# A change to a kernel

A Trainium2 kernel in raw Bass. Each change is traced through the code before it is run; then its result is given, and at the end why.

## The inputs

From the reference program:

~~~python
kernel_name = 'mk_perceiver_d2_seqx_r8_c82c2b'
~~~

The reference program's inputs, by name, type and shape:

~~~text
x: float32 [128, 32, 128]
ctx_768: float32 [128, 257, 96]
L0_xattn_Wq: float32 [128, 1024]
L0_xattn_Wk: float32 [96, 1024]
L0_xattn_Wv: float32 [96, 1024]
L0_xattn_Wo: float32 [1024, 128]
L0_xattn_bo: float32 [128]
L0_attn_Wq: float32 [128, 16, 64]
L0_attn_Wk: float32 [128, 16, 64]
L0_attn_Wv: float32 [128, 16, 64]
L0_attn_Wo: float32 [16, 64, 128]
L0_attn_proj: float32 [64, 64]
L0_attn_W1: float32 [128, 512]
L0_attn_b1: float32 [512]
L0_attn_W2: float32 [512, 128]
L0_attn_b2: float32 [128]
L0_attn_ln1_g: float32 [128]
L0_attn_ln1_b: float32 [128]
L0_attn_ln2_g: float32 [128]
L0_attn_ln2_b: float32 [128]
L0_ffn_gate_w: float32 [8, 128]
L0_ffn_w1: float32 [8, 128, 128]
L0_ffn_b1: float32 [8, 128]
L0_ffn_w2: float32 [8, 128, 128]
L0_ffn_b2: float32 [8, 128]
L0_ffn_w3: float32 [8, 128, 128]
L0_ffn_b3: float32 [8, 128]
L0_ffn_sw1: float32 [256, 128]
L0_ffn_sw2: float32 [256, 128]
L0_ffn_sw3: float32 [128, 256]
L1_xattn_q_w: float32 [128, 128]
L1_xattn_q_b: float32 [128]
L1_xattn_kv_w: float32 [96, 256]
L1_xattn_kv_b: float32 [256]
L1_xattn_proj_w: float32 [128, 128]
L1_xattn_proj_b: float32 [128]
L1_attn_Wq: float32 [128, 128]
L1_attn_Wk: float32 [128, 128]
L1_attn_Wv: float32 [128, 128]
L1_attn_Wo: float32 [128, 128]
L1_attn_bo: float32 [128]
L1_ffn_gate_w: float32 [32, 128]
L1_ffn_expert_gate: float32 [32, 64, 128]
L1_ffn_expert_up: float32 [32, 64, 128]
L1_ffn_expert_down: float32 [32, 128, 64]
L1_ffn_shared_gate_w: float32 [64, 128]
L1_ffn_shared_up_w: float32 [64, 128]
L1_ffn_shared_down_w: float32 [128, 64]
~~~

## The kernel

This version passes the check below. Parts that the changes do not touch are left out, as marked.

~~~python
from contextlib import ExitStack
import numpy as np
import concourse.bass as bass
from concourse import mybir
F32 = mybir.dt.float32
F32R = mybir.dt.float32r
ACT = mybir.ActivationFunctionType
ALU = mybir.AluOpType
AX = mybir.AxisListType
B, N, D = 128, 32, 128
P = 128
T = B * N // P
SEQ = P // N
C, CA = 96, 97
NK = 257
H = 16
HG = 4
NQ = 3
DH0 = 64
# ... lines 20 to 23 left out
FF = 512
E0, E1 = 8, 32
# ... lines 26 to 42 stand in the diff
        sb = lambda n, s: ctx.enter_context(nc.sbuf_tensor(n, s, F32))
        self.x = sb("x", [P, T, D])
        self.stats = sb("stats", [P, T, 6])
        self.mean = sb("mean", [P, T])
        self.half = sb("half", [P, 5, T])
# ... lines 48 to 50 left out
        self.ident = sb("ident", [P, P])
        self.sems = []
        self.ps = ctx.enter_context(nc.psum_tensor("ps", [P, 8, 512], F32))
    def sem(self, name):
        self.sems.append(self.nc.alloc_semaphore(name))
        return self.sems[-1]
    def clear_sems(self):
# ... lines 58 to 69 stand in the diff
    nc.vector.tensor_tensor(h[:, 0, :], col(1), col(4), ALU.add)
    nc.vector.tensor_tensor(h[:, 1, :], col(1), col(4), ALU.subtract)
    nc.vector.tensor_tensor(h[:, 2, :], col(2), col(5), ALU.add).then_inc(ln, 1)
# ... lines 73 to 75 left out
    nc.vector.tensor_scalar(h[:, 4, :], h[:, 2, :], 1.0 / D, eps, ALU.mult, ALU.add).then_inc(ln, 1)
    dve.wait_ge(ln, 2)
    nc.vector.scalar_tensor_tensor(k.var_eps[:, :], h[:, 3, :], 0.25, h[:, 4, :], ALU.mult, ALU.add).then_inc(ln, 1)
# ... lines 79 to 84 left out
def normalise(nc, k, out, t):
    return nc.vector.tensor_scalar(out, at(k.x, t), k.mean[:, bass.ds(t, 1)], k.rstd[:, bass.ds(t, 1)],
                                   ALU.subtract, ALU.mult)
def split(nc, dve, hi, lo, src, count, n):
    nc.vector.tensor_copy(hi, src).then_inc(count, 1)
    dve.wait_ge(count, n + 1)
# ... lines 91 to 95 left out
def stage_xattn(nc, k, w, ctx_q, ctx_k, ctx_l, last_mask, scratch, next_loads, x_dram, ident):
    name = "l0"
# ... lines 98 to 140 stand in the diff
            tile(0, 0, 1, first=True)
            with eng.Fori(0, (T - 4) // 2) as i:
# ... lines 143 to 148 left out
        def _(sp):
            def load_q(t, j):
# ... lines 151 to 178 stand in the diff
                    sp.dma_start(last_w[row:row + HG, :, :],
                                 scratch.rearrange("(t b) (g h d) -> b h g t d", b=SEQ, g=HG, h=HG)[b, h4]
                                 ).then_inc(lw_in, 16)
            for dst, src in next_loads:
                sp.dma_start(dst[:], src).then_inc(next_in, 16)
            with sp.Fori(1, T // 2) as i:
                for j in range(2):
                    sp.wait_ge(s_mm, 4 * (2 * i + j) - 4)
                    load_q(2 * i + j, j)
                    sp.wait_ge(o_mm, 4 * (2 * i + j) - 4)
                    load_k(2 * i + j, j)
            sp.wait_ge(next_in, 16 * len(next_loads))
        @block.tensor
# ... lines 192 to 201 stand in the diff
                pe.wait_ge(qk_in, 32)
                for h in range(H):
                    c, r = h // 2, 64 * (h % 2)
# ... lines 205 to 233 stand in the diff
                    if c == NQ - 1 and last_chunk is not None:
                        pe.wait_ge(q_sb, last_chunk)
                    for hg in range(HG):
                        r = N * hg
# ... lines 238 to 341 stand in the diff
                    nc.vector.tensor_reduce(nmax[:, par, 2 * half:2 * half + 2],
                                            ps[:, S_B + 2 * half:S_B + 2 * half + 2, 0:NK], AX.X, ALU.max,
                                            negate=True).then_inc(nm_ok, 1)
# ... lines 345 to 393 stand in the diff
                    nc.vector.nop(nofuse=True)
                nc.vector.bn_stats(at(k.stats, t), at(k.x, t)).then_inc(counted, 1)
# ... lines 396 to 402 stand in the diff
            for par in range(2):
                values(par)
            maxima(0, 0)
            dve.wait_ge(made, 4)
# ... lines 407 to 449 stand in the diff
                    for g in range(2):
                        made_a = ps[:, 2 * par + g, :].rearrange("p (r c n) -> p c r n", r=2, c=2)
                        to = A2[:, n, par:HG:2, 2 * N * g:2 * N * g + 2 * N].rearrange("p c (r m) -> p c r m", r=2)
                        last = nc.scalar.mul(to, made_a[:, :, :, N * n:N * n + N], scale)
# ... lines 454 to 478 stand in the diff
                nc.gpsimd.tensor_tensor(last_bd[:, j, :, :], last_pT[:, None, :].to_broadcast([P, SEQ, N]),
# ... lines 480 to 491 stand in the diff
    sizes = {"ka": [CA, D], "va": [CA, D], "wq": [P, D], "wo": [P, D], "hm4": [P, HG], "head_mask": [P, H], "qb": [P, 1]}
    sb = lambda n, size: ctx.enter_context(nc.sbuf_tensor(f"l1_{n}", size, F32))
    bufs = {n: sb(n, size) for n, size in sizes.items()}
    bufs["ctxl"], bufs["last_m"], bufs["ctxT"] = sb("ctxl", [CA, B]), sb("last_m", [P, SEQ]), sb("ctxT", [CA, 3, SEQ * NK])
# ... lines 496 to 498 left out
def stage_heads(nc, k, w, bufs, ctx_t, scratch, next_loads):
    name = "l1"
    with ExitStack() as ctx:
        sb = lambda n, s: ctx.enter_context(nc.sbuf_tensor(f"{name}_{n}", s, F32))
        sem = lambda n: k.sem(f"{name}_{n}")
        ps = k.ps
        scale = DH1 ** -0.5
        ka, va, wq, wo, hm4, hm, qb, ctxl, last_m, ctxT = [bufs[n] for n in (
# ... lines 507 to 510 left out
        W = sb("W", [B, H, D])
        made, v_ok, masked, w_sb = sem("made"), sem("v_ok"), sem("masked"), sem("w_sb")
        K_W, V_AT = NK - 1, NK
        kv = sb("kv", [P, 2, SEQ, 2 * NK])
        xn, xnT, qT = sb("xn", [P, D]), sb("xnT", [P, P]), sb("qT", [P, P])
        shift = sb("shift", [P, T])
        qbd = sb("qbd", [P, 2, SEQ, HG, N])
        probs = sb("probs", [P, SEQ, HG, NK])
        nmax, den, rden = sb("nmax", [P, SEQ, HG]), sb("den", [P, SEQ, HG]), sb("rden", [P, SEQ, HG])
        pT = sb("pT", [P, 2, 2, HG * P])
        last_p = sb("last_p", [P, 2, N])
        last_pT = sb("last_pT", [P, N])
        last_bd = sb("last_bd", [P, SEQ, N])
        last_w = sb("last_w", [P, T, D])
        oT = sb("oT", [P, 2, HG, SEQ, N])
        S_B, T_B, KV_B, O_B = 0, 4, 6, 7
        X_AT, Q_AT, OUT_AT = 0, P, 2 * P
        ln, sh_ok, xn_ok, xt_mm, xt_sb = sem("ln"), sem("sh_ok"), sem("xn_ok"), sem("xt_mm"), sem("xt_sb")
        q_mm, q_sb, qbd_ok, kl_ok = sem("q_mm"), sem("q_sb"), sem("qbd_ok"), sem("kl_ok")
        kv_mm, kv_sb, s_mm, nm_ok, exp_ok = sem("kv_mm"), sem("kv_sb"), sem("s_mm"), sem("nm_ok"), sem("exp_ok")
        rd_ok, norm_ok, lp_ok = sem("rd_ok"), sem("norm_ok"), sem("lp_ok")
        t_mm, pt_ok, o_mm, o_sb = sem("t_mm"), sem("pt_ok"), sem("o_mm"), sem("o_sb")
        lt_ok, last_ok, out_mm, x_ok = sem("lt_ok"), sem("last_ok"), sem("out_mm"), sem("x_ok")
        cleared, lp_set, w_out, lw_in, next_in = sem("cleared"), sem("lp_set"), sem("w_out"), sem("lw_in"), sem("next_in")
# ... lines 535 to 572 left out
            def turn_x(t):
                pe.wait_ge(xn_ok, t + 1)
                nc.tensor.transpose(ps[:, T_B, X_AT:X_AT + P], xn[:, :], k.ident[:, :]).then_inc(xt_mm, 1)
            def queries(t):
                pe.wait_ge(xt_sb, t + 1)
                nc.tensor.matmul(ps[:, T_B, Q_AT:Q_AT + P], wq[:, :], xnT[:, :], start=True, stop=True).then_inc(q_mm, 1)
# ... lines 579 to 687 left out
            def maxima(v, b, half):
                dve.wait_ge(s_mm, v + 1)
                nc.vector.tensor_reduce(nmax[:, b, 2 * half:2 * half + 2],
                                        ps[:, S_B + 2 * half:S_B + 2 * half + 2, 0:NK], AX.X, ALU.max,
                                        negate=True).then_inc(nm_ok, 1)
# ... lines 693 to 695 left out
            def moved(v, b):
                for kt in range(2):
                    dve.wait_ge(t_mm, 2 * v + kt + 1)
                    nc.vector.tensor_copy(pT[:, b % 2, kt, :], ps[:, T_B + kt, :]).then_inc(pt_ok, 1)
# ... lines 700 to 702 left out
            def residual(t):
                dve.wait_ge(out_mm, t + 1)
                xt = at(k.x, t)
                nc.vector.tensor_tensor(xt, ps[:, T_B, OUT_AT:OUT_AT + D], xt, ALU.add).then_inc(x_ok, 1)
            def count(t):
                dve.wait_ge(x_ok, t + 1)
                nc.vector.nop(nofuse=True)
                nc.vector.bn_stats(at(k.stats, t), at(k.x, t))
# ... lines 711 to 755 left out
            def normal(t):
                nc.scalar.activation(xn[:, :], at(k.x, t), ACT.Identity, bias=shift[:, bass.ds(t, 1)],
                                     scale=k.rstd[:, bass.ds(t, 1)]).then_inc(xn_ok, 1)
            def turned(t):
                act.wait_ge(xt_mm, t + 1)
                nc.scalar.copy(xnT[:, :], ps[:, T_B, X_AT:X_AT + P]).then_inc(xt_sb, 1)
# ... lines 762 to 765 left out
            def exps(v, b, half):
                act.wait_ge(nm_ok, 2 * v + half + 1)
                for hg in (2 * half, 2 * half + 1):
                    nc.scalar.activation(probs[:, b, hg, :], ps[:, S_B + hg, 0:NK], ACT.Exp,
                                         bias=nmax[:, b, hg:hg + 1], accum_out=den[:, b, hg:hg + 1]
                                         ).then_inc(exp_ok, 1)
# ... lines 772 to 849 left out
def performer_weights(nc, ctx, w):
# ... lines 851 to 854 left out
    bufs = {n: ctx.enter_context(nc.sbuf_tensor(f"enc_{n}", size, F32)) for n, size in sizes.items()}
    return bufs, [(bufs[n], w[n]) for n in sizes]
def stage_performer(nc, k, bufs, kept):
    dn = float(DH0) ** -0.25
    with ExitStack() as ctx:
        sb = lambda n, s: ctx.enter_context(nc.sbuf_tensor(f"enc_{n}", s, F32))
        ps = k.ps
# ... lines 862 to 864 left out
        w1, w2, b1, rows = [bufs[n] for n in ("w1", "w2", "b1", "rows")]
        with ExitStack() as att:
            sb = lambda n, s: att.enter_context(nc.sbuf_tensor(f"enc_{n}", s, F32))
            sbr = lambda n, s: att.enter_context(nc.sbuf_tensor(f"enc_{n}", s, F32R))
# ... lines 869 to 881 left out
            pr, pT = sb("pr", [P, H, N]), sb("pT", [P, H, N])
# ... lines 883 to 1114 left out
                def turned(g):
                    act.wait_ge(xt_mm, g + 1)
                    if g > 1:
                        act.wait_ge(xl_ok, g - 1)
                    nc.scalar.copy(xf[:, g % 2, :], ps[:, X_B + g % 2, :]).then_inc(xf_ok, 1)
# ... lines 1120 to 1172 left out
                def residual(t, j):
                    dve.wait_ge(xr_ok, t + 1)
                    dve.wait_ge(wo_mm, t + 1)
                    nc.vector.tensor_tensor(at(res, t), ps[:, BD, 0:D], xr[:, j, :], ALU.add).then_inc(res_ok, 1)
                def count(t):
                    dve.wait_ge(res_ok, t + 1)
                    nc.vector.nop(nofuse=True)
                    nc.vector.bn_stats(at(k.stats, t), at(res, t))
# ... lines 1181 to 1329 left out
                def normal(g, j):
                    for n in range(PART):
                        t = PART * g + n
                        nc.vector.tensor_scalar(n4[:, j, n, :], at(res, t), k.mean[:, bass.ds(t, 1)],
                                                k.rstd[:, bass.ds(t, 1)], ALU.subtract, ALU.mult).then_inc(n_ok, 1)
# ... lines 1335 to 1379 left out
                def turned(g, j):
                    act.wait_ge(tr_mm, g + 1)
                    nc.scalar.copy(nT[:, j, :], ps[:, T_B + j, :]).then_inc(tr_ok, 1)
# ... lines 1383 to 1480 left out
    xn, xnT = sb("xn_r", [P, 2, D]), sb("xnT_r", [P, 2, P])
    xn_ok, xt_mm, xt_sb, lg_mm = sem("xn_ok_r"), sem("xt_mm_r"), sem("xt_sb_r"), sem("lg_mm")
    ps = k.ps
# ... lines 1484 to 1509 left out
        sb = lambda n, s: ctx.enter_context(nc.sbuf_tensor(f"m0_{n}", s, F32))
        sbr = lambda n, s: ctx.enter_context(nc.sbuf_tensor(f"m0_{n}", s, F32R))
        sem = lambda n: k.sem(f"m0_{n}")
        ps = k.ps
# ... lines 1514 to 1518 left out
        wide, bias = sbr("wide", [P, 4, ED]), sbr("bias", [P, 3, ED])
        one, ones = sb("one", [P, P]), sbr("ones", [P, P])
        xs, xt, rt = sbr("xs", [P, T, 2, P]), sbr("xt", [P, 2, 2, P]), sbr("rt", [P, 2, P])
# ... lines 1522 to 1528 left out
        z, hT, g3, pr = sb("z", [P, ED]), sb("hT", [P, ED]), sb("g3", [P, ED]), sb("pr", [P, ED])
        half, quarter, y = sb("half", [P, 4 * D]), sb("quarter", [P, 2 * D]), sb("y", [P, D])
        sa, sh = sb("sa", [P, 2 * P]), sb("sh", [P, 2 * P])
        (g_in, w_in, ln, sh_set, xv_ok, xa_ok, xt_mm, xf_ok, xh_ok, xl_ok, lg_mm, st, ex_ok, rp_mm, rp_ok, rk, gain_ok) = [
            sem(n) for n in ("g_in w_in ln sh_set xv_ok xa_ok xt_mm xf_ok xh_ok xl_ok lg_mm st ex_ok rp_mm rp_ok rk "
                             "gain_ok").split()]
# ... lines 1535 to 1540 left out
        next_in, row_ok = sem("next_in"), sem("row_ok")
        H1, X3, HT, UP, ZO = 0, 2, 4, 6, 7
        X_B, L_B, R_B = 0, 2, 4
# ... lines 1544 to 1546 left out
        both = lambda pair: ps[:, pair:pair + 2, :].rearrange("p a b -> p (a b)")
# ... lines 1548 to 1666 left out
            def turned(g):
                act.wait_ge(xt_mm, g + 1)
                nc.scalar.copy(xf[:, 4 * g:4 * g + 4, :], four(X_B + g % 2)).then_inc(xf_ok, 1)
# ... lines 1670 to 1705 left out
            def normal(g):
                if g > 1:
                    dve.wait_ge(xt_mm, g - 1)
                for n in (0, 1):
                    last = normalise(nc, k, xn4[:, g % 2, n, :], 4 * g + n)
                last.then_inc(xv_ok, 1)
# ... lines 1712 to 1743 left out
            def count(t):
                dve.wait_ge(sum_ok, t + 1)
                nc.vector.nop(nofuse=True)
                nc.vector.bn_stats(at(k.stats, t), at(k.x, t))
# ... lines 1748 to 1886 left out
        sb = lambda n, s: ctx.enter_context(nc.sbuf_tensor(f"al_{n}", s, F32))
        sem = lambda n: k.sem(f"al_{n}")
        ps = k.ps
        wq, wk, wv, wo, bo, alibi, hm4 = bufs
        wide, raw = moe["wide"], (moe["wg"], moe["wu"])
        HALF = wide.shape[-1] // 2
        next_in, wh_ok = sem("next_in"), sem("wh_ok")
# ... lines 1894 to 1896 left out
        xn, xnT = sb("xn", [P, D]), sb("xnT", [P, 2, P])
# ... lines 1898 to 1900 left out
        e, pT = sb("e", [P, H, N]), sb("pT", [P, 2, H, N])
# ... lines 1902 to 1908 left out
        S_B, KQ_B, V_B, O_B, X_B = 0, 4, 5, 6, 7
# ... lines 1910 to 2000 left out
            def normal(t):
                nc.scalar.activation(xn[:, :], at(k.x, t), ACT.Identity, bias=shift[:, bass.ds(t, 1)],
                                     scale=k.rstd[:, bass.ds(t, 1)]).then_inc(xn_ok, 1)
# ... lines 2004 to 2048 left out
            def residual(t):
                dve.wait_ge(bo_ok, t + 1)
                dve.wait_ge(wo_mm, t + 1)
                xt = at(k.x, t)
                nc.vector.tensor_tensor(xt, ps[:, X_B, W_AT:W_AT + D], xt, ALU.add).then_inc(x_ok, 1)
# ... lines 2054 to 2057 left out
            def count(t):
                dve.wait_ge(x_ok, t + 2)
                nc.vector.nop(nofuse=True)
                nc.vector.bn_stats(at(k.stats, t), at(k.x, t))
# ... lines 2062 to 2099 left out
def stage_moe1(nc, k, bufs, out_dram, comb_d):
    NX, NG, NCH, RANK_OPS = E1 + 1, T // 4, E1 // 2 + 1, 14
    NV, TURN_AT, LAG = NG * NCH, 10, 2
    BLOCKS = [(0, 2), (2, 6), (6, 12), (12, NCH)]
    with ExitStack() as ctx:
        sb = lambda n, s: ctx.enter_context(nc.sbuf_tensor(f"m1_{n}", s, F32))
        sbr = lambda n, s: ctx.enter_context(nc.sbuf_tensor(f"m1_{n}", s, F32R))
        sem = lambda n: k.sem(f"m1_{n}")
        ps = k.ps
        wd, wide, gate, lower = [bufs[n] for n in ("wd", "wide", "gate", "lower")]
        xs = sbr("xs", [P, T, 2, P])
# ... lines 2111 to 2119 left out
        (ln, sh_ok, xv_ok, xa_ok, xt_mm, xf_ok, xh_ok, xl_ok, lg_mm, sg_sc, ones_ok, rk) = [sem(n) for n in (
            "ln sh_ok xv_ok xa_ok xt_mm xf_ok xh_ok xl_ok lg_mm sg_sc ones_ok rk").split()]
        (g_mm, u_mm, sg_ok, hh_ok, h_ok, dn_mm, cb_ok, ct_mm, ct_ok, ct_out, x_ok, stored) = [sem(n) for n in (
            "g_mm u_mm sg_ok hh_ok h_ok dn_mm cb_ok ct_mm ct_ok ct_out x_ok stored").split()]
        back = [sem(f"back{n}") for n in range(len(BLOCKS))]
        GU_B, CT_B, ACC = 0, 4, 6
        X_B, L_B, FIRST_B = 0, 2, 5
# ... lines 2127 to 2237 left out
            def turned(g):
                act.wait_ge(xt_mm, g + 1)
                nc.scalar.copy(turned_in(g), four(X_B + g % 2)).then_inc(xf_ok, 1)
# ... lines 2241 to 2274 left out
            def normal(g):
                if g > 1:
                    dve.wait_ge(xt_mm, g - 1)
                for n in (0, 1):
                    last = normalise(nc, k, xn4[:, g % 2, n, :], 4 * g + n)
                last.then_inc(xv_ok, 1)
# ... lines 2281 to 2378 left out
        def _(pool):
# ... lines 2380 to 2382 left out
            def weigh(v, g, c):
                rows, n = rows_of(c), block_of(c)
# ... lines 2385 to 2389 left out
                nc.gpsimd.tensor_tensor(h, h, cb[0:rows, c, :], ALU.mult).then_inc(h_ok, 1)
# ... lines 2391 to 2394 left out
def program(nc, d, out, scratch, kept, combined):
    with ExitStack() as ctx:
        k = Core(nc, ctx)
# ... lines 2398 to 2404 stand in the diff
            heads, heads_loads = heads_weights(nc, layer1, {n[3:]: a for n, a in d.items() if n.startswith("a1_")},
# ... lines 2406 to 2412 left out
def layout(v):
    f = np.float32
    rows = lambda a, n=P: np.broadcast_to(np.asarray(a), (n, np.asarray(a).shape[-1]))
    x = np.asarray(v["x"]).reshape(B * N, D)
    c = np.asarray(v["ctx_768"])
# ... lines 2418 to 2435 stand in the diff
    d["a1_wo"] = np.asarray(v["L1_xattn_proj_w"])
# ... lines 2437 to 2475 left out
    both = lambda e, sh: np.concatenate([np.asarray(v[e]).reshape(E1 * I1, D), np.asarray(v[sh])]).T
# ... lines 2477 to 2492 left out
    scratch = nc.dram_tensor("scratch", (B, H * D), F32, kind="Internal").ap()
# ... lines 2494 to 2498 left out
~~~

## The check

Each version is built for the chip and then run in the instruction-level simulator with its race detector on. The run must end, and the outputs must be finite and agree with the reference within bounds. A version can fail by a data race, a semaphore race, a deadlock, NaN or inf, wrong values, a read of memory that it has not written, or a refusal by the build. The simulator fills memory that was never written with NaN and refuses most reads of bytes that still belong to an earlier tile.

## Change 1, to the kernel above

~~~diff
--- before.py
+++ after.py
@@ -26,17 +26,6 @@
 I1 = 64
 def at(ap, t):
     return ap[:, bass.ds(t, 1), :].rearrange("p t n -> p (t n)")
-class Chain:
-    def __init__(self, eng, sem, per_tile):
-        self.eng, self.sem, self.per, self.base, self.n = eng, sem, per_tile, 0, 0
-    def tile(self, t):
-        self.base, self.n = t * self.per, 0
-    def done(self, ins):
-        self.n += 1
-        ins.then_inc(self.sem, 1)
-        self.eng.wait_ge(self.sem, self.base + self.n)
-    def end(self):
-        assert self.n == self.per, (self.n, self.per)
 class Core:
     def __init__(self, nc, ctx):
         self.nc = nc
@@ -58,12 +47,6 @@
         self.nc.clear_and_free_semaphores(self.sems)
         self.nc.all_engine_barrier()
         self.sems = []
-def add_to_x_and_count(nc, k, chain, t, psum, bias, xs=None):
-    xt = at(k.x, t)
-    chain.done(nc.vector.tensor_tensor(xt, psum, xt, ALU.add))
-    chain.done(nc.vector.tensor_tensor(xt, xt, bias, ALU.add))
-    nc.vector.nop(nofuse=True)
-    return nc.vector.bn_stats(at(k.stats, t), xt)
 def rstd_dve(nc, k, dve, ln, eps):
     col = lambda n: k.stats[:, :, n:n + 1].rearrange("p t o -> p (t o)")
     h = k.half
@@ -98,43 +81,51 @@
     with ExitStack() as ctx:
         sb = lambda n, s: ctx.enter_context(nc.sbuf_tensor(f"{name}_{n}", s, F32))
         sem = lambda n: k.sem(f"{name}_{n}")
+        ps = k.ps
+        scale = DH0 ** -0.5
+        NB = 8
         A2 = sb("A2", [P, NQ, HG, P])
-        U2 = sb("U2", [P, NQ * HG, D])
-        bo = sb("bo", [P, D])
-        W = sb("W", [B, H, D])
-        w_in = sem("w_in")
-        ps = k.ps
-        made, a_sb, ua_sb, uv_sb = sem("made"), sem("a_sb"), sem("ua_sb"), sem("uv_sb")
-        wa_sb, wv_sb, u2a_sb, u2v_sb = sem("wa_sb"), sem("wv_sb"), sem("u2a_sb"), sem("u2v_sb")
-        U = sb("U", [CA, H, D])
+        U2 = sb("U2", [P, NQ, HG, D])
+        KW = SEQ * NB * C
+        early = sb("early", [P, H // 2 * (2 * D + 2 * CA)])
+        half_h = lambda at_n, n: early[:, at_n:at_n + H // 2 * n].rearrange("p (c n) -> p c n", c=H // 2)
+        wqT, wo = half_h(0, D), half_h(H // 2 * D, D)
+        wkT, wvT = half_h(H * D, CA), half_h(H * D + H // 2 * CA, CA)
+        late = sb("late", [P, 2 * H * D])
+        W = late[:, 0:H * D].rearrange("p (h d) -> p h d", h=H)
+        U = late[0:CA, H * D:2 * H * D].rearrange("p (h d) -> p h d", h=H)
+        oT = [late[:, j * NQ * HG * P:(j + 1) * NQ * HG * P].rearrange("p (k g b n) -> p k g b n", k=NQ, g=HG, b=SEQ)
+              for j in range(2)]
         ctxl = sb("ctxl", [CA, B])
-        wqT, wkT = sb("wqT", [P, H // 2, D]), sb("wkT", [P, H // 2, CA])
-        wvT, wo = sb("wvT", [P, H // 2, CA]), sb("wo", [P, H // 2, D])
-        scale = DH0 ** -0.5
-        x_in, qk_in, vo_in = [sem(f"x_in{q}") for q in range(4)], sem("qk_in"), sem("vo_in")
         ctxQ = sb("ctxQ", [P, 2, NQ, SEQ * NK])
-        ctxK = sb("ctxK", [P, 2, SEQ * 2 * C])
+        ctxK0 = sb("ctxK", [P, KW])
+        ctxK = [a[:, 0:KW].rearrange("p (b m c) -> p b m c", b=SEQ, m=NB) for a in (ctxK0, early)]
         xn = sb("xn", [P, D])
         xnT = sb("xnT", [P, P])
         q1 = sb("q1", [P, 2, NQ, SEQ, HG * N])
-        probs = sb("probs", [P, SEQ, HG, NK])
+        probs = sb("probs", [P, 2, HG, NK])
+        pn = sb("pn", [P, 2, HG, NB * N])
         nmax, den, rden = sb("nmax", [P, SEQ, HG]), sb("den", [P, SEQ, HG]), sb("rden", [P, SEQ, HG])
-        pT = sb("pT", [P, 2, HG * P])
+        pT = sb("pT", [P, 2, HG, NB, N])
         last_p = sb("last_p", [P, 2, N])
         last_pT = sb("last_pT", [P, N])
         last_bd = sb("last_bd", [P, 2, SEQ, N])
         last_m = sb("last_m", [P, SEQ])
         last_w = sb("last_w", [P, T, D])
-        oT = sb("oT", [P, 2, NQ * HG, SEQ, N])
-        S_B, T_B, A_B, O_B, X_AT = 0, 4, 6, 7, NQ * P
+        S_B, W_B = 0, 4
+        Q_B, Y_B, X_B = S_B, W_B, W_B + 1
+        parts = {1: range(0, 3), 2: range(3, 6), 3: range(6, NQ * HG)}
+        made, ua_sb, uv_sb, a_sb = sem("made"), sem("ua_sb"), sem("uv_sb"), sem("a_sb")
+        wa_sb, wv_sb, u2a_sb, u2v_sb = sem("wa_sb"), sem("wv_sb"), sem("u2a_sb"), sem("u2v_sb")
+        w_in, qk_in, vo_in = sem("w_in"), sem("qk_in"), sem("vo_in")
+        x_in = [sem(f"x_in{q}") for q in range(4)]
         ln, xn_ok, xt_mm, xt_sb = sem("ln"), sem("xn_ok"), sem("xt_mm"), sem("xt_sb")
         q_mm, q_sb, s_mm, nm_ok = sem("q_mm"), sem("q_sb"), sem("s_mm"), sem("nm_ok")
-        exp_ok, norm_ok, t_mm = sem("exp_ok"), sem("norm_ok"), sem("t_mm")
-        pt_a, pt_v, o_mm, o_sb = sem("pt_a"), sem("pt_v"), sem("o_mm"), sem("o_sb")
-        out_mm, x_ok, steps, last_ok = sem("out_mm"), sem("x_ok"), sem("steps"), sem("last_ok")
+        exp_ok, rd_ok, norm_ok, pt_ok = sem("exp_ok"), sem("rd_ok"), sem("norm_ok"), sem("pt_ok")
+        o_mm, oa_sb, ov_sb = sem("o_mm"), sem("oa_sb"), sem("ov_sb")
+        out_mm, x_ok, last_ok = sem("out_mm"), sem("x_ok"), sem("last_ok")
         m_in, cleared, w_out, lw_in = sem("m_in"), sem("cleared"), sem("w_out"), sem("lw_in")
-        counted = sem("counted")
-        next_in, rd_ok, lp_ok, lp_set, lt_ok = sem("next_in"), sem("rd_ok"), sem("lp_ok"), sem("lp_set"), sem("lt_ok")
+        counted, next_in, lp_ok, lp_set, lt_ok = sem("counted"), sem("next_in"), sem("lp_ok"), sem("lp_set"), sem("lt_ok")
         ctx_in = [sem("ctx_in0"), sem("ctx_in1")]
         block = ctx.enter_context(nc.Block())
         def tiles(eng, tile):
@@ -151,28 +142,29 @@
                 sp.dma_start(ctxQ[:, j, :, :].rearrange("p c n -> p (c n)"), ctx_q[bass.ds(t, 1), :, :].rearrange(
                     "t c n -> c (t n)")).then_inc(ctx_in[j], 16)
             def load_k(t, j):
-                sp.dma_start(ctxK[:, j, :], ctx_k[bass.ds(t, 1), :, :].rearrange(
+                sp.dma_start((ctxK0, early)[j][:, 0:KW], ctx_k[bass.ds(t, 1), :, :].rearrange(
                     "t c n -> c (t n)")).then_inc(ctx_in[j], 16)
-            sp.dma_start(wqT[:], w["wqT"]).then_inc(qk_in, 16)
-            sp.dma_start(wkT[:], w["wkT"]).then_inc(qk_in, 16)
+            sp.dma_start(wqT, w["wqT"]).then_inc(qk_in, 16)
+            sp.dma_start(wkT, w["wkT"]).then_inc(qk_in, 16)
             for q in range(4):
                 sp.dma_start(k.x[:, q * T // 4:(q + 1) * T // 4, :], x_dram.rearrange(
                     "(q t p) d -> q p t d", q=4, p=P)[q]).then_inc(x_in[q], 16)
-            sp.dma_start(wvT[:], w["wvT"]).then_inc(vo_in, 16)
-            sp.dma_start(wo[:], w["wo"]).then_inc(vo_in, 16)
+            sp.dma_start(wvT, w["wvT"]).then_inc(vo_in, 16)
+            sp.dma_start(wo, w["wo"]).then_inc(vo_in, 16)
             sp.dma_start(k.ident[:, :], ident).then_inc(w_in, 16)
             load_q(0, 0)
             sp.dma_start(ctxl[:], ctx_l).then_inc(w_in, 16)
-            sp.dma_start(bo[:], w["bo"]).then_inc(w_in, 16)
             load_k(0, 0)
             sp.dma_start(last_m[:, :], last_mask).then_inc(m_in, 16)
             load_q(1, 1)
-            load_k(1, 1)
             sp.wait_ge(wa_sb, 2)
             sp.wait_ge(wv_sb, 2)
-            sp.dma_start(scratch, W[:, :, :].rearrange("p h d -> p (h d)")).then_inc(w_out, 16)
+            sp.dma_start(scratch, W.rearrange("p h d -> p (h d)")).then_inc(w_out, 16)
+            sp.wait_ge(made, 5)
+            load_k(1, 1)
             sp.wait_ge(w_out, 16)
             sp.wait_ge(cleared, 1)
+            sp.dma_start(last_w[SEQ * HG:SEQ * HG + 1, :, :], w["bo"]).then_inc(lw_in, 16)
             for h4 in range(HG):
                 for b in range(SEQ):
                     row = N * h4 + HG * b
@@ -192,10 +184,10 @@
         def _(pe):
             def turn_x(t):
                 pe.wait_ge(xn_ok, t + 1)
-                nc.tensor.transpose(ps[:, O_B, X_AT:X_AT + P], xn[:, :], k.ident[:, :]).then_inc(xt_mm, 1)
-            def queries(c):
+                nc.tensor.transpose(ps[:, X_B, 0:P], xn[:, :], k.ident[:, :]).then_inc(xt_mm, 1)
+            def queries(c, bank=Q_B):
                 for h in range(HG):
-                    last_i = nc.tensor.matmul(ps[:, T_B + 1, h * P:h * P + P], A2[:, c, h, :], xnT[:, :],
+                    last_i = nc.tensor.matmul(ps[:, bank, h * P:h * P + P], A2[:, c, h, :], xnT[:, :],
                                               start=True, stop=True)
                 last_i.then_inc(q_mm, 1)
             def make_queries():
@@ -205,29 +197,30 @@
                     last_i = nc.tensor.matmul(ps[:, 2 * (h % 2) + c // 4, (c % 4) * P:(c % 4) * P + CA],
                                               wqT[r:r + 64, c, :], wkT[r:r + 64, c, :], start=True, stop=True)
                 last_i.then_inc(made, 1)
-            def make_values(half):
+            def make_values(half, bank):
                 for h in range(8 * half, 8 * half + 8):
                     c, r = h // 2, 64 * (h % 2)
-                    last_i = nc.tensor.matmul(ps[0:CA, T_B + 2 * (h % 2), (c % 4) * P:(c % 4) * P + P],
+                    last_i = nc.tensor.matmul(ps[0:CA, bank + 2 * (h % 2), (c % 4) * P:(c % 4) * P + P],
                                               wvT[r:r + 64, c, :], wo[r:r + 64, c, :], start=True, stop=True)
                 last_i.then_inc(made, 1)
             def make_last():
-                pe.wait_ge(uv_sb, 2)
                 for g in range(HG):
-                    last_i = nc.tensor.matmul(ps[:, T_B + g, :], ctxl[:, :], U[:, HG * g:HG * g + HG, :],
+                    last_i = nc.tensor.matmul(ps[:, W_B + g, :], ctxl[:, :], U[:, HG * g:HG * g + HG, :],
                                               start=True, stop=True)
                 last_i.then_inc(made, 1)
             def make_chunks():
                 pe.wait_ge(wa_sb, 2)
                 pe.wait_ge(wv_sb, 2)
                 pe.nop(nofuse=True)
-                for h in range(H):
-                    c, q, i, r = h // 2, 64 * (h % 2), h % HG, N * (h // HG)
+                for g in range(HG):
+                    for i in range(NQ):
+                        c, q = 2 * g + i // 2, 64 * (i % 2)
+                        nc.tensor.matmul(ps[0:C, W_B + i, g * D:g * D + D], wvT[q:q + 64, c, 0:C], wo[q:q + 64, c, :],
+                                         start=True, stop=True)
+                for g in range(HG):
                     for n in range(NQ):
-                        bank = T_B + 2 * (i % 2) + n // 2
-                        at_n = (2 * (n % 2) + i // 2) * D
-                        last_i = nc.tensor.matmul(ps[r:r + N, bank, at_n:at_n + D], wvT[q:q + 64, c, N * n:N * n + N],
-                                                  wo[q:q + 64, c, :], start=True, stop=True)
+                        last_i = nc.tensor.matmul(ps[C:P, W_B + n, g * D:g * D + D], wvT[64:P, 2 * g + 1, N * n:N * n + N],
+                                                  wo[64:P, 2 * g + 1, :], start=True, stop=True)
                 last_i.then_inc(made, 1)
             def scores(b, j, last_chunk=None):
                 for c in range(NQ):
@@ -238,104 +231,99 @@
                         last_i = nc.tensor.matmul(ps[:, S_B + hg, 0:NK], q1[r:r + N, j, c, b, :],
                                                   ctxQ[r:r + N, j, c, b * NK:b * NK + NK], start=c == 0, stop=c == NQ - 1)
                 last_i.then_inc(s_mm, 1)
-            def sum_heads(n, j, t):
-                if n == 0:
-                    pe.wait_ge(o_sb, 4 * t + 5)
-                    pe.wait_ge(x_ok, t + 1)
-                for i in range(HG * n, HG * n + HG):
-                    nc.tensor.matmul(ps[:, A_B, 0:D], oT[:, j, i, :, :].rearrange("c b n -> c (b n)"), U2[:, i, :],
-                                     start=i == 0, stop=False)
-                if n == NQ - 1:
-                    pe.wait_ge(lw_in, 16 * HG * SEQ)
+            def weigh_ctx(v, b, j):
+                pe.wait_ge(pt_ok, v + 1)
+                pe.wait_ge(oa_sb, v + 1)
+                pe.wait_ge(ov_sb, v + 1)
+                pe.nop(nofuse=True)
+                for m in range(NB):
+                    for h in range(HG):
+                        r = N * h
+                        last_i = nc.tensor.matmul(ps[0:C, W_B + h, 0:P], ctxK[j][r:r + N, b, m, :], pT[r:r + N, b % 2, :, m, :],
+                                                  start=m == 0, stop=m == NB - 1)
+                last_i.then_inc(o_mm, 1)
+            def sum_heads(t, j, items, end):
+                for i in items:
+                    n, g = i // HG, i % HG
+                    last_i = nc.tensor.matmul(ps[:, Y_B, 0:D], oT[j][:, n, g, :, :].rearrange("p b n -> p (b n)"),
+                                              U2[:, n, g, :], start=i == items[0], stop=not end and i == items[-1])
+                if end:
+                    pe.wait_ge(lw_in, 16 * (HG * SEQ + 1))
                     pe.wait_ge(last_ok, t + 1)
                     pe.nop(nofuse=True)
-                    nc.tensor.matmul(ps[:, A_B, 0:D], last_bd[:, j, :, :].rearrange("p b n -> p (b n)"),
-                                     at(last_w, t), start=False, stop=True).then_inc(out_mm, 1)
-            def turn_probs(t, b, has_query):
-                u = 4 * t + b
-                pe.wait_ge(norm_ok, u + 1)
-                if has_query:
-                    pe.wait_ge(q_sb, NQ * t + NQ + b)
-                for kt in range(2):
-                    for hg in range(HG):
-                        last_i = nc.tensor.transpose(ps[:, T_B + kt, hg * P:hg * P + P],
-                                                     probs[:, b, hg, kt * P:kt * P + P], k.ident[:, :])
-                    last_i.then_inc(t_mm, 1)
-            def weigh_ctx(v, b, j):
-                pe.wait_ge(pt_a, v + 1)
-                pe.wait_ge(pt_v, v + 1)
-                pe.wait_ge(o_sb, v + 1)
-                for c in range(NQ):
-                    for kt in range(2):
-                        at_k = (b * 2 + kt) * C + N * c
-                        for hg in range(HG):
-                            last_i = nc.tensor.matmul(ps[N * hg:N * hg + N, O_B, c * P:c * P + P],
-                                                      ctxK[:, j, at_k:at_k + N], pT[:, kt, P * hg:P * hg + P],
-                                                      start=kt == 0, stop=kt == 1)
-                last_i.then_inc(o_mm, 1)
+                    last_i = nc.tensor.matmul(ps[:, Y_B, 0:D], last_bd[:, j, :, :].rearrange("p b n -> p (b n)"),
+                                              at(last_w, t), start=False, stop=True)
+                last_i.then_inc(out_mm, 1)
             def tile(t, j, fills, first=False, x_after=True, last=False):
                 for b in range(SEQ):
                     u = 4 * t + b
                     start_unit = first and b == 0
-                    has_query = not last and b > 0
-                    has_x = not last and b == 0
-                    if has_query:
-                        pe.wait_ge(pt_v, u)
-                        queries(b - 1)
-                    if has_x:
-                        if not first:
-                            pe.wait_ge(o_sb, u)
-                        turn_x(t + 1)
                     if b < SEQ - 1:
+                        if not last:
+                            pe.wait_ge(q_sb, NQ * t + NQ + b)
                         pe.wait_ge(exp_ok, 4 * u + 4)
                         scores(b + 1, j)
                     elif not last:
-                        pe.wait_ge(q_sb, NQ * t + 2 * NQ - 1)
+                        pe.wait_ge(q_sb, NQ * t + 2 * NQ)
                         pe.wait_ge(ctx_in[1 - j], 32 * fills)
                         pe.wait_ge(exp_ok, 4 * u + 4)
-                        scores(0, 1 - j, last_chunk=NQ * t + 2 * NQ)
-                    if has_x:
-                        pe.wait_ge(xt_sb, t + 2)
+                        scores(0, 1 - j)
                     if start_unit:
                         make_chunks()
+                        turn_x(1)
                         pe.wait_ge(u2a_sb, 2)
-                        pe.wait_ge(u2v_sb, 2)
-                    if not start_unit:
+                        pe.wait_ge(u2v_sb, 1)
+                    else:
+                        if b == (1 if first else 0) and not last:
+                            pe.wait_ge(xt_sb, t + 2)
+                        if not first:
+                            pe.wait_ge(x_ok, 3 * t - 2 + max(b - 1, 0))
                         weigh_ctx(u - 1, (b - 1) % SEQ, j if b else 1 - j)
-                    turn_probs(t, b, has_query)
-                    if b < NQ and not first:
-                        sum_heads(b, 1 - j, t - 1)
+                    if b < NQ and not last:
+                        if start_unit:
+                            pe.wait_ge(xt_sb, 2)
+                        pe.wait_ge(exp_ok, 4 * u + 5)
+                        queries(b)
+                    if b > 0 and not first:
+                        pe.wait_ge(oa_sb, 4 * t + 1)
+                        pe.wait_ge(ov_sb, u + 1)
+                        sum_heads(t - 1, 1 - j, parts[b], b == SEQ - 1)
+                    if b == SEQ - 1 and x_after:
+                        pe.wait_ge(ov_sb, u + 1)
+                        turn_x(t + 2)
             make_queries()
             pe.wait_ge(vo_in, 32)
-            make_values(0)
-            pe.wait_ge(w_in, 48)
+            make_values(0, W_B)
+            pe.wait_ge(w_in, 32)
             turn_x(0)
             pe.wait_ge(ua_sb, 2)
-            make_values(1)
+            make_values(1, S_B)
             pe.wait_ge(xt_sb, 1)
             for c in range(NQ):
                 pe.wait_ge(a_sb, 2 * c + 2)
-                if c:
-                    pe.wait_ge(q_sb, c)
-                queries(c)
+                if c == 2:
+                    pe.wait_ge(q_sb, 1)
+                queries(c, (W_B + 3, X_B)[c % 2])
+            pe.wait_ge(uv_sb, 2)
             pe.wait_ge(q_sb, NQ)
             pe.wait_ge(ctx_in[0], 32)
             scores(0, 0)
             make_last()
-            pe.wait_ge(wv_sb, 2)
             tiles(pe, tile)
+            pe.wait_ge(x_ok, 3 * T - 2)
             weigh_ctx(4 * T - 1, SEQ - 1, (T - 1) % 2)
-            for n in range(NQ):
-                sum_heads(n, (T - 1) % 2, T - 1)
+            pe.wait_ge(oa_sb, 4 * T + 1)
+            pe.wait_ge(ov_sb, 4 * T + 1)
+            sum_heads(T - 1, (T - 1) % 2, range(NQ * HG), True)
         @block.vector
         def _(dve):
             def turned(t):
                 dve.wait_ge(xt_mm, t + 1)
-                nc.vector.tensor_copy(xnT[:, :], ps[:, O_B, X_AT:X_AT + P]).then_inc(xt_sb, 1)
+                nc.vector.tensor_copy(xnT[:, :], ps[:, X_B, 0:P]).then_inc(xt_sb, 1)
             def moved(v, b, j):
                 dve.wait_ge(o_mm, v + 1)
-                nc.vector.tensor_copy(oT[:, j, :, b, :], ps[:, O_B, 0:NQ * P].rearrange("c (h n) -> c h n", n=N)
-                                      ).then_inc(o_sb, 1)
+                nc.vector.tensor_copy(oT[j][0:C, :, :, b, :], ps[0:C, W_B:W_B + NQ, 0:P].rearrange(
+                    "c k (g n) -> c k g n", n=N)).then_inc(ov_sb, 1)
             def maxima(u, par):
                 dve.wait_ge(s_mm, u + 1)
                 for half in range(2):
@@ -345,49 +333,59 @@
             def inverse(u, b):
                 dve.wait_ge(exp_ok, 4 * u + 4)
                 nc.vector.reciprocal(rden[:, b, :], den[:, b, :]).then_inc(rd_ok, 1)
+            def turn_probs(u, b):
+                dve.wait_ge(norm_ok, u + 1)
+                nc.vector.transpose(pT[:, b % 2, :, :, :].rearrange("p g m n -> p (g m n)"),
+                                    pn[:, b % 2, :, :].rearrange("p g n -> p (g n)")).then_inc(pt_ok, 1)
             def turn_last(t, j):
                 dve.wait_ge(lp_ok, 4 * t + 4)
                 nc.vector.transpose(last_pT[:, :], last_p[:, j, :]).then_inc(lt_ok, 1)
-            def chunk(par, n):
-                many = 2 - n
-                return nc.vector.tensor_copy(
-                    U2[:, :, :].rearrange("p (n i) d -> p n i d", n=NQ)[:, 2 * n:2 * n + many, par:HG:2, :],
-                    ps[:, T_B + 2 * par + n, 0:2 * many * D].rearrange("p (n c m) -> p n c m", n=many, c=2))
-            def residual(t):
-                dve.wait_ge(out_mm, t + 1)
-                add_to_x_and_count(nc, k, chain, t, ps[:, A_B, 0:D], bo[:, :]).then_inc(x_ok, 1)
+            def residual(n, t):
+                dve.wait_ge(out_mm, n + 1)
+                xt = at(k.x, t)
+                nc.vector.tensor_tensor(xt, ps[:, Y_B, 0:D], xt, ALU.add).then_inc(x_ok, 1)
+            def count(n, t):
+                dve.wait_ge(x_ok, n + 2)
+                nc.vector.nop(nofuse=True)
+                nc.vector.bn_stats(at(k.stats, t), at(k.x, t))
             def tile(t, j, fills, first=False, x_after=True, last=False):
-                chain.tile(0 if first else 2 * t - 2)
                 for b in range(SEQ):
                     u = 4 * t + b
-                    if b == 0 and not last:
-                        turned(t + 1)
-                    if b < SEQ - 1 or not last:
-                        maxima(u + 1, (b + 1) % SEQ)
-                    if b == 2 and x_after:
-                        normalise(nc, k, xn[:, :], t + 2).then_inc(xn_ok, 1)
-                    if not (first and b == 0):
-                        moved(u - 1, (b - 1) % SEQ, j if b else 1 - j)
+                    has_s = b < SEQ - 1 or not last
                     if b == 0 and not first:
                         turn_last(t - 1, 1 - j)
+                    if has_s:
+                        maxima(u + 1, (b + 1) % SEQ)
                     if first and b == 0:
                         dve.wait_ge(made, 5)
-                        for n in range(2):
-                            chunk(1, n).then_inc(u2v_sb, 1)
-                    dve.wait_ge(t_mm, 2 * u + 2)
-                    nc.vector.tensor_copy(pT[:, 1, :], ps[:, T_B + 1, :]).then_inc(pt_v, 1)
-                    if b < SEQ - 1 or not last:
+                        nc.vector.tensor_copy(U2[:, 1, :, :], ps[:, W_B + 1, :].rearrange("p (g d) -> p g d", g=HG)
+                                              ).then_inc(u2v_sb, 1)
+                        turned(1)
+                        dve.wait_ge(w_out, 16)
+                    else:
+                        moved(u - 1, (b - 1) % SEQ, j if b else 1 - j)
+                    turn_probs(u, b)
+                    if has_s:
                         inverse(u + 1, (b + 1) % SEQ)
-                    if b == NQ - 1 and not first:
-                        residual(t - 1)
+                    if b > 0 and not first:
+                        residual(3 * t - 4 + b, t - 1)
+                        if b == SEQ - 1:
+                            count(3 * t - 1, t - 1)
+                    if b == 0 and x_after:
+                        normalise(nc, k, xn[:, :], t + 2).then_inc(xn_ok, 1)
+                    if b == SEQ - 1 and x_after:
+                        turned(t + 2)
             def values(par):
-                nc.vector.tensor_copy(U[:, 8 + par:16:2, :], ps[0:CA, T_B + 2 * par, :].rearrange(
+                nc.vector.tensor_copy(U[:, 8 + par:16:2, :], ps[0:CA, S_B + 2 * par, :].rearrange(
                     "p (c n) -> p c n", c=4)).then_inc(uv_sb, 1)
             def last_values(g):
-                nc.vector.tensor_copy(W[:, HG * g:HG * g + HG, :], ps[:, T_B + g, :].rearrange(
+                nc.vector.tensor_copy(W[:, HG * g:HG * g + HG, :], ps[:, W_B + g, :].rearrange(
                     "p (c n) -> p c n", c=HG)).then_inc(wv_sb, 1)
             dve.sem_inc(x_ok, 1)
+            dve.sem_inc(ov_sb, 1)
             nc.vector.memset(last_p[:, :, :], 0.0).then_inc(lp_set, 1)
+            dve.wait_ge(lp_set, 1)
+            nc.vector.memset(last_p[0:N, :, SEQ * HG:SEQ * HG + 1], 1.0).then_inc(lp_set, 1)
             for t in range(T):
                 if t % (T // 4) == 0:
                     dve.wait_ge(x_in[4 * t // T], 16)
@@ -396,7 +394,6 @@
             dve.wait_ge(counted, T)
             rstd_dve(nc, k, dve, ln, EPS_LN)
             normalise(nc, k, xn[:, :], 0).then_inc(xn_ok, 1)
-            chain = Chain(dve, steps, 1)
             turned(0)
             normalise(nc, k, xn[:, :], 1).then_inc(xn_ok, 1)
             dve.wait_ge(made, 3)
@@ -407,43 +404,49 @@
             for g in (3, 0):
                 last_values(g)
             inverse(0, 0)
-            dve.sem_inc(o_sb, 1)
             tiles(dve, tile)
             moved(4 * T - 1, SEQ - 1, (T - 1) % 2)
             turn_last(T - 1, (T - 1) % 2)
-            residual(T - 1)
+            residual(3 * T - 3, T - 1)
+            count(3 * T - 3, T - 1)
         @block.scalar
         def _(act):
-            def exps(u, par):
+            def exps(u, par, again=True):
+                if again:
+                    act.wait_ge(lp_ok, u - 1)
                 for hg in range(HG):
                     if hg % 2 == 0:
                         act.wait_ge(nm_ok, 2 * u + hg // 2 + 1)
-                    nc.scalar.activation(probs[:, par, hg, :], ps[:, S_B + hg, 0:NK], ACT.Exp,
+                    nc.scalar.activation(probs[:, par % 2, hg, :], ps[:, S_B + hg, 0:NK], ACT.Exp,
                                          bias=nmax[:, par, hg:hg + 1], accum_out=den[:, par, hg:hg + 1]
                                          ).then_inc(exp_ok, 1)
-            def chunk(par, n):
-                many = 2 - n
-                return nc.scalar.copy(
-                    U2[:, :, :].rearrange("p (n i) d -> p n i d", n=NQ)[:, 2 * n:2 * n + many, par:HG:2, :],
-                    ps[:, T_B + 2 * par + n, 0:2 * many * D].rearrange("p (n c m) -> p n c m", n=many, c=2))
-            def queries(n, j, i):
+            def queries(n, j, i, bank=Q_B):
                 act.wait_ge(q_mm, n + 1)
                 nc.scalar.copy(q1[:, j, i, :, :].rearrange("c b (h n) -> c h b n", h=HG),
-                                      ps[:, T_B + 1, :].rearrange("c (h b n) -> c h b n", h=HG, b=SEQ)
-                                      ).then_inc(q_sb, 1)
+                               ps[:, bank, :].rearrange("c (h b n) -> c h b n", h=HG, b=SEQ)).then_inc(q_sb, 1)
+            def moved(v, b, j):
+                act.wait_ge(o_mm, v + 1)
+                for n in range(NQ):
+                    last = nc.scalar.copy(oT[j][C:P, n, :, b, :], ps[N * n:N * n + N, W_B + NQ, 0:P].rearrange(
+                        "c (g n) -> c g n", n=N))
+                last.then_inc(oa_sb, 1)
             def tile(t, j, fills, first=False, x_after=True, last=False):
                 for b in range(SEQ):
                     u = 4 * t + b
-                    if b and not last:
-                        queries(NQ * t + NQ + b - 1, 1 - j, b - 1)
+                    start_unit = first and b == 0
                     if b < SEQ - 1 or not last:
-                        exps(u + 1, (b + 1) % SEQ)
-                    if first and b == 0:
+                        exps(u + 1, (b + 1) % SEQ, again=not start_unit)
+                    if start_unit:
                         act.wait_ge(made, 5)
-                        for n in range(2):
-                            chunk(0, n).then_inc(u2a_sb, 1)
-                    act.wait_ge(t_mm, 2 * u + 1)
-                    nc.scalar.copy(pT[:, 0, :], ps[:, T_B, :]).then_inc(pt_a, 1)
+                        for n in (0, 2):
+                            nc.scalar.copy(U2[:, n, :, :], ps[:, W_B + n, :].rearrange("p (g d) -> p g d", g=HG)
+                                           ).then_inc(u2a_sb, 1)
+                        act.wait_ge(w_out, 16)
+                    if b < NQ and not last:
+                        queries(NQ * t + NQ + b, 1 - j, b)
+                    if not start_unit:
+                        moved(u - 1, (b - 1) % SEQ, j if b else 1 - j)
+            act.sem_inc(oa_sb, 1)
             act.wait_ge(made, 1)
             for n in range(NQ):
                 for par in range(2):
@@ -454,25 +457,27 @@
                     last.then_inc(a_sb, 1)
             act.wait_ge(made, 2)
             for par in range(2):
-                nc.scalar.copy(U[:, par:8:2, :], ps[0:CA, T_B + 2 * par, :].rearrange("p (c n) -> p c n", c=4)
+                nc.scalar.copy(U[:, par:8:2, :], ps[0:CA, W_B + 2 * par, :].rearrange("p (c n) -> p c n", c=4)
                                ).then_inc(ua_sb, 1)
             rstd_act(nc, k, act, ln)
             for i in range(NQ):
-                queries(i, 0, i)
-            exps(0, 0)
+                queries(i, 0, i, (W_B + 3, X_B)[i % 2])
+            exps(0, 0, again=False)
             act.wait_ge(made, 4)
             for g in (1, 2):
-                nc.scalar.copy(W[:, HG * g:HG * g + HG, :], ps[:, T_B + g, :].rearrange("p (c n) -> p c n", c=HG)
+                nc.scalar.copy(W[:, HG * g:HG * g + HG, :], ps[:, W_B + g, :].rearrange("p (c n) -> p c n", c=HG)
                                ).then_inc(wa_sb, 1)
             tiles(act, tile)
+            moved(4 * T - 1, SEQ - 1, (T - 1) % 2)
         @block.gpsimd
         def _(pool):
-            def normal(u, b, j):
+            def normal(u, b, j, again):
                 pool.wait_ge(rd_ok, u + 1)
-                pr = probs[:, b, :, 0:NK - 1]
-                nc.gpsimd.tensor_tensor(pr, pr, rden[:, b, :, None].to_broadcast([P, HG, NK - 1]),
-                                        ALU.mult).then_inc(norm_ok, 1)
-                nc.gpsimd.tensor_tensor(last_p[:, j, HG * b:HG * b + HG], probs[:, b, :, NK - 1], rden[:, b, :],
+                if again:
+                    pool.wait_ge(pt_ok, u - 1)
+                nc.gpsimd.tensor_tensor(pn[:, b % 2, :, :], probs[:, b % 2, :, 0:NK - 1],
+                                        rden[:, b, :, None].to_broadcast([P, HG, NK - 1]), ALU.mult).then_inc(norm_ok, 1)
+                nc.gpsimd.tensor_tensor(last_p[:, j, HG * b:HG * b + HG], probs[:, b % 2, :, NK - 1], rden[:, b, :],
                                         ALU.mult).then_inc(lp_ok, 1)
             def spread_last(t, j):
                 pool.wait_ge(lt_ok, t + 1)
@@ -480,12 +485,12 @@
                                         last_m[:, :, None].to_broadcast([P, SEQ, N]), ALU.mult).then_inc(last_ok, 1)
             def tile(t, j, fills, first=False, x_after=True, last=False):
                 for b in range(SEQ):
-                    normal(4 * t + b, b, j)
+                    normal(4 * t + b, b, j, again=not first or b > 1)
                     if b == 0 and not first:
                         spread_last(t - 1, 1 - j)
             nc.gpsimd.memset(last_w[:, :, :], 0.0).then_inc(cleared, 1)
             pool.wait_ge(m_in, 16)
-            pool.wait_ge(lp_set, 1)
+            pool.wait_ge(lp_set, 2)
             tiles(pool, tile)
             spread_last(T - 1, (T - 1) % 2)
 def heads_weights(nc, ctx, w, ctx_t, ctx_l, last_mask):
@@ -2398,7 +2403,7 @@
         with ExitStack() as layer0:
             enc, enc_loads = performer_weights(nc, layer0, {n[2:]: a for n, a in d.items() if n.startswith("e_")})
             stage_xattn(nc, k, {n[3:]: a for n, a in d.items() if n.startswith("a0_")},
-                        d["ctx_q"], d["ctx_k"], d["ctx_l"], d["last_mask"], scratch, enc_loads, d["x"], d["ident"])
+                        d["ctx_q"], d["ctx_k"], d["ctx_l"], d["last_mask1"], scratch, enc_loads, d["x"], d["ident"])
             stage_performer(nc, k, enc, kept)
         k.clear_sems()
         with ExitStack() as layer1:
@@ -2418,18 +2423,18 @@
     ca = np.concatenate([c, np.ones((B, NK, 1), f)], axis=2).reshape(T, SEQ, NK, CA)
     ctx_t = ca.transpose(0, 3, 1, 2).reshape(T, CA, SEQ * NK)[:, :C]
     ctx_q = np.tile(ctx_t.reshape(T, NQ, N, SEQ * NK).transpose(0, 2, 1, 3), (1, HG, 1, 1)).reshape(T, P, NQ * SEQ * NK)
-    ctx_k = ca[:, :, :256, :C].reshape(T, SEQ, 2, P, C).transpose(0, 3, 1, 2, 4).reshape(T, P, SEQ * 2 * C)
+    ctx_k = ca[:, :, :256, :C].reshape(T, SEQ, 8, N, C).transpose(0, 3, 1, 2, 4).reshape(T, N, SEQ * 8 * C)
+    ctx_k = np.tile(ctx_k, (1, HG, 1))
     ctx_l = ca[:, :, 256].reshape(B, CA).T
     last_mask = np.tile(np.repeat(np.eye(2 * SEQ, SEQ, dtype=f), HG, axis=0), (HG, 1))
     pad = lambda a: np.concatenate([a, np.zeros((a.shape[0], 1), f)], axis=1)
     two = lambda a: a.reshape(H // 2, P, a.shape[1]).transpose(1, 0, 2)
-    d = {"x": x, "ident": np.eye(P, dtype=f), "ctx_t": ctx_t, "ctx_q": ctx_q, "ctx_k": ctx_k, "ctx_l": ctx_l,
-         "last_mask": last_mask}
+    d = {"x": x, "ident": np.eye(P, dtype=f), "ctx_t": ctx_t, "ctx_q": ctx_q, "ctx_k": ctx_k, "ctx_l": ctx_l}
     d["a0_wqT"] = two(np.asarray(v["L0_xattn_Wq"]).T)
     d["a0_wkT"] = two(pad(np.asarray(v["L0_xattn_Wk"]).T))
     d["a0_wvT"] = two(pad(np.asarray(v["L0_xattn_Wv"]).T))
     d["a0_wo"] = two(np.asarray(v["L0_xattn_Wo"]))
-    d["a0_bo"] = rows(v["L0_xattn_bo"])
+    d["a0_bo"] = np.tile(np.asarray(v["L0_xattn_bo"])[None, None], (1, T, 1))
     kv = np.concatenate([np.asarray(v["L1_xattn_kv_w"]), np.asarray(v["L1_xattn_kv_b"])[None]], axis=0)
     d["a1_ka"], d["a1_va"] = kv[:, :D], kv[:, D:]
     d["a1_wq"] = np.asarray(v["L1_xattn_q_w"])
~~~

### Trace

Step 1. Hunks in order.
- `Chain` and `add_to_x_and_count` go.
- Buffers: `early` and `late` overlay wqT/wkT/wvT/wo with the second `ctxK`, and W/U with `oT`. `probs` shrinks to 2 slots, `pn` is new, `bo` goes.
- Banks: `S_B, W_B = 0, 4` and `Q_B, Y_B, X_B = S_B, W_B, W_B + 1`, so Q is bank 0, Y bank 4, X bank 5.
- Semaphores: pt_ok, oa_sb and ov_sb replace pt_a, pt_v and o_sb; steps and t_mm go.
- SP: `load_k(1, 1)` moves behind `made` 5; `bo` goes into `last_w` row 16.
- PE: new `weigh_ctx`, three-part `sum_heads`, `make_chunks` layout, `tile` order.
- DVE: 32x32 transposes of `pn`, `moved`, three residuals per tile. ACT: `moved` for bank 7, exps gated by lp_ok. Pool: writes `pn`.
- Host: `ctx_k` tiled over 4 row groups, `a0_bo` tiled, `last_mask1` passed.

Step 2. Sizes. `early` has 8*(256+194) = 3600 words and KW is 4*8*96 = 3072, which fits. `late` has 4096; two oT slots take 3072. The stage's large buffers sum to about 33.7k words against about 34.4k before, so space shrinks.

Step 3. Arithmetic. Head is 4*hg + h: scores put h in partition group h and hg in bank hg. The block transpose gives pT[32h+k, g, m, n], and `ctxK[j][r:r+N, b, m, :]` holds key 32m+k in each row group. Bank W_B+h then holds [channel, (g n)]. DVE moves h = 0..2 into `oT[0:C, k]`; ACT moves h = 3's 32-channel pieces into `oT[C:P, n]`. `make_chunks` puts head 4g+i in rows 0:96 and head 4g+3's chunk n in rows 96:128 of bank W_B+n. These match in `sum_heads`.

Step 4. Row tiles. In `weigh_ctx`, row tile 32h writes bank 4+h, one bank per tile. In `make_chunks`, row tiles 0 and 64 share banks 4 and 6 only in different quadrants (0:96 against 96:128), and bank 5 gets row tile 64 alone. The Trainium skill's PSUM page sets the measured collision at bank and quadrant, though it also quotes a stricter vendor rule by bank; on the measured rule no pair collides.

Step 5. Prologue banks. `make_values(0, W_B)` writes 4 and 6; `turn_x(0)` writes 5; `make_values(1, S_B)` writes 0 and 2 after `ua_sb` 2, which ACT raises behind its reads of banks 0 to 3 in FIFO order. Start-up queries use 7, 5, 7: bank 5 follows `xt_sb` 1, and the second use of 7 follows `q_sb` 1. `scores(0, 0)` follows `uv_sb` 2 and `q_sb` 3. `make_last` writes 4..7 after those readers. These close.

Step 6. First unit, PE, t = 0, b = 0: after `scores(1, 0)` the code is
`make_chunks()`, `turn_x(1)`, `pe.wait_ge(u2a_sb, 2)`, `pe.wait_ge(u2v_sb, 1)`.
`make_chunks` fills bank W_B+1 = 5, columns 0:512, with the n = 1 products and raises made to 5. `turn_x(1)` then writes `ps[:, X_B, 0:P]`, which is bank 5, columns 0:128: the g = 0 product for U2[1].

Question: has DVE read bank 5 by then? Its reader is `nc.vector.tensor_copy(U2[:, 1, :, :], ps[:, W_B + 1, :]...)`, released by `dve.wait_ge(made, 5)`. The only wait inside `turn_x(1)` is `pe.wait_ge(xn_ok, 2)`. xn_ok's second increment is `normalise(nc, k, xn[:, :], 1)`, which DVE issues before `dve.wait_ge(made, 3)`, so long before made 5; it orders nothing against the U2 copy. The wait that would cover the copy, `u2v_sb` 1, stands after the transpose.

Could the copy be ordered some other way? DVE reaches it after `maxima(1, 1)`, and made 5 rises only as the last chunk matmul completes. The transpose is the next PE instruction. So the copy is released just as the transpose becomes free to run, with no edge either way. It is a write against a read of the same bytes, bank and quadrants, on two engines. The PSUM page says such a pair raises a collision and spoils the reads. If the transpose lands first, U2[:, 1, 0, :] holds normalised x instead of weights.

Step 7. Later uses of bank 5. `turn_x(t + 2)` at b = 3 follows `pe.wait_ge(ov_sb, u + 1)`: at t = 0, u = 3 this is 4, the initial 1 plus moved(0..2), so the DVE reader of banks 4 to 6 is done. The next `weigh_ctx` waits `xt_sb` t + 2 at b = 0 (b = 1 in the first tile). At t = 10, b = 0, that is xt_sb 12, after turned(11). Only the start unit is open.

Step 8. Bank 4. residual numbers for t = 1 are n = 0, 1, 2 and x_ok starts at 1. `weigh_ctx` waits `3 * t - 2 + max(b - 1, 0)`: 1, 1, 2, 3 for t = 1, so each Y read precedes the overwrite, and the next `out_mm` also carries the order for the repeated update of x. Final: x_ok 3*32-2 = 94, then `count(93, 31)` waits 95 = 1+93+1. Counts agree.

Step 9. Overlays. `load_k(1, 1)` into `early` waits made 5, after the last weight read. `moved` into `late` follows `dve.wait_ge(w_out, 16)` on DVE and `act.wait_ge(w_out, 16)` on ACT; U's last reader `make_last` precedes made 4. `exps` waits lp_ok u-1 before reusing a `probs` slot; Pool waits pt_ok u-1 before reusing `pn`. DVE reuses pT only after `moved(u-1)` saw o_mm. All ordered.

Step 10. Progress. In unit 0 PE needs U2 copies, which need made 5 only, then xt_sb 2 from `turned(1)`, which needs xt_mm 2, already issued. At b = 1 scores wait q_sb 4, from ACT's queries(3) after q_mm 4. No cycle appears.

Step 11. Bias. `last_w` row 16 is free, since the scratch rows are 32*h4 + 4*b to +3; `last_p` column 16 is set to 1 on 0:32. Who fills `last_mask1` lies in left-out lines, so no verdict rests on it.

Step 12. Ranking. The unordered PE transpose into bank 5 against the DVE read of `ps[:, W_B + 1, :]` is met in the first unit of the first tile, and on every schedule no edge exists. Wrong values would be its consequence, not a separate fault. The forecast is a data race on PSUM bank 5.

Verdict before the run: it fails with a data race (chance of passing: 5 in 100).

### Result

The version failed with a data race.

~~~text
PsumBankConflict: PSUM bank conflict (core 0): DVE READ(ps) and the earlier PE WRITE(ps) both use PSUM bank 5, partitions 0-31, and nothing orders them: the earlier instruction is PE instruction #98 and engine DVE is only synchronized with PE instructions through #97.
Prior Instruction I-264 :  PE Matmult wait:S[l0_xn_ok]>=2 out=[dt.float32@ps_set+2560:[[4096, 128], [1, 128]]] in=[dt.float32@ident_set:[[128, 128], [1, 128]], dt.float32@l0_xn_set:[[128, 128], [1, 128]]] start_tensor_calc=True stop_tensor_calc=True is_transpose=True tile_size=(128, 128) tile_position=(0, 0)  update:S[l0_xt_mm]++1
Current Instruction I-1889 : DVE TensorCopy wait:S[l0_made]>=5 out=[dt.float32@l0_U2_set+512:[[1536, 128], [1, 512]]] in=[dt.float32@ps_set+2560:[[4096, 128], [1, 512]]]  update:S[l0_u2v_sb]++1
~~~

## Trying a fix

Step 6 found this fault: PE instruction #98, the transpose waiting on l0_xn_ok >= 2, is `turn_x(1)`; the DVE TensorCopy is the U2 copy, synchronized only through #97. Both use bank 5. The transpose has to follow `u2v_sb` 1.

~~~diff
--- before.py
+++ after.py
@@ -271,7 +271,7 @@
                     if start_unit:
                         make_chunks()
-                        turn_x(1)
                         pe.wait_ge(u2a_sb, 2)
                         pe.wait_ge(u2v_sb, 1)
+                        turn_x(1)
                     else:
                         if b == (1 if first else 0) and not last:
~~~

`u2v_sb` rises as the U2 copy completes, so the transpose follows the read of bank 5. No cycle arises: both U2 waits need `made` 5, and DVE reaches `turned(1)` only after its copy. No count or buffer changes. Later uses of bank 5 stay covered by `ov_sb` and `xt_sb`. The remaining risk is a second fault behind the first, or the left-out contents of `last_mask1`. Chance of passing: 85 in 100.

The patched version passed the check.

The pass confirms the ordering of bank 5 in the simulator; the patched version was not run on a chip. The patch cures the fault and keeps the change. It gives up any overlap of `turn_x(1)` with the U2 copies, ACT's included, though those read banks 4 and 6: placing it between a leading `u2v_sb` wait and the `u2a_sb` wait would do. Naming `last_mask1` as a risk rested on left-out lines.

## Why change 1 failed

The rule is that two engines may not touch one PSUM bank and quadrant unordered; the Trainium skill's PSUM page measured the collision and the wrong reads. Before the change, PE issued the first tile's `turn_x(t + 1)` ahead of `make_chunks()` and waited `xt_sb` t + 2 between them, so the transpose had been read before the chunks were written.

A chip run would be exposed too: where the accesses overlap it errs, and where the transpose lands first, U2[:, 1, 0, :] takes transposed x for weights.

The trace in hindsight. Step 6 decided it, and the patched version's pass bears it out.

Step 9 holds: `load_k(1, 1)` waits made 5, after the last weight read, and `exps` waits lp_ok u-1 whenever it reuses a `probs` slot; the two calls without `again` are exps(0) and exps(1), the first uses of the slots. Step 10's "made 5 only" is too short: in queue order DVE's U2 copy also stands behind `maxima(1, 1)` and ACT's copies behind exps(1). Both hang on `scores(1, 0)`, which PE issues before `make_chunks`, so its conclusion stands.

Step 11 rested on left-out lines for `last_mask1` and said so; the pass shows that the input exists. The pass also bears out, for the simulator, the conclusions of steps 3, 8 and 10. Step 4's vendor rule by bank stays open for a chip.

To carry over. When a PSUM bank is shared under two names, here `X_B` and `W_B + 1`, check at each new write that a wait, direct or by way of another engine, orders it after the other engine's read of the previous contents, in the start-up path as well as in the steady loop.
